# A change to a kernel

A Trainium2 kernel in Tile. Each change is traced through the code before it is run; then its result is given, and at the end why.

## The inputs

From the reference program:

~~~python
kernel_name = 'mk_pixart_seq_d2_seqx_r4_0e4c78'
~~~

The reference program's inputs, by name, type and shape:

~~~text
x: float32 [4, 512, 256]
cond_1024: float32 [4, 256]
ctx_1024: float32 [4, 64, 256]
mask_BxS2_bf0: bool [4, 64]
L0_xcond_ada_w: float32 [256, 1536]
L0_xcond_ada_b: float32 [1536]
L0_xcond_qkv_w: float32 [256, 768]
L0_xcond_qkv_b: float32 [768]
L0_xcond_sa_proj_w: float32 [256, 256]
L0_xcond_sa_proj_b: float32 [256]
L0_xcond_q_w: float32 [256, 256]
L0_xcond_q_b: float32 [256]
L0_xcond_kv_w: float32 [256, 512]
L0_xcond_kv_b: float32 [512]
L0_xcond_ca_proj_w: float32 [256, 256]
L0_xcond_ca_proj_b: float32 [256]
L0_xcond_fc1_w: float32 [256, 1024]
L0_xcond_fc1_b: float32 [1024]
L0_xcond_fc2_w: float32 [1024, 256]
L0_xcond_fc2_b: float32 [256]
L1_xcond_W_mod: float32 [256, 1536]
L1_xcond_b_mod: float32 [1536]
L1_xcond_W_qkv: float32 [256, 768]
L1_xcond_b_qkv: float32 [768]
L1_xcond_W_proj: float32 [256, 256]
L1_xcond_b_proj: float32 [256]
L1_xcond_W_qc: float32 [256, 256]
L1_xcond_b_qc: float32 [256]
L1_xcond_W_kvc: float32 [256, 512]
L1_xcond_b_kvc: float32 [512]
L1_xcond_W_cproj: float32 [256, 256]
L1_xcond_b_cproj: float32 [256]
L1_xcond_W_mlp1: float32 [256, 1024]
L1_xcond_b_mlp1: float32 [1024]
L1_xcond_W_mlp2: float32 [1024, 256]
L1_xcond_b_mlp2: float32 [256]
~~~

## The kernel

This version passes the check below. Lines that stand in the diff are not repeated here, as marked.

~~~python
from contextlib import ExitStack, nullcontext
import concourse.bass as bass
import concourse.tile as tile
from concourse import mybir
from concourse.masks import make_identity
from concourse._compat import with_exitstack
F32 = mybir.dt.float32
F32R = mybir.dt.float32r
I32 = mybir.dt.int32
AF = mybir.ActivationFunctionType
ALU = mybir.AluOpType
AX = mybir.AxisListType
PSUM = bass.MemoryType.PSUM
B, N, D, S, DF = 4, 512, 256, 64, 1024
NT = N // 128
EPS = 1e-6
SCALE = 0.25
BIG = 1e30
def rowb(ap, n=128):
    return ap.unsqueeze(0).broadcast_to([n, ap.shape[-1]])
def raw(ap):
    return ap.bitcast(F32)
class Stream:
    def __init__(self, gen, ahead=None):
        self.gen, self.used, self.done, self.ahead = gen, 0.0, False, ahead
    def step(self):
        try:
            with self.ahead() if self.ahead else nullcontext():
                self.used += next(self.gen) or 1.0
        except StopIteration:
            self.done = True
def side_by_side(*streams):
    live = [[s, s.used, q, r] for s, q, r in streams if not s.done]
    while live:
        e = min(live, key=lambda e: (e[0].used - e[1]) / (e[2] * e[3]))
        s, start, quota, _ = e
        if s.used - start >= quota - 1e-6:
            live.remove(e)
            continue
        s.step()
        if s.done:
            live.remove(e)
def run(gen):
    for _ in gen:
        pass
@with_exitstack
def tile_pixart2(ctx: ExitStack, tc: tile.TileContext, a: dict, out: bass.AP):
    nc = tc.nc
    pe, dve, act, pool, sp = nc.tensor, nc.vector, nc.scalar, nc.gpsimd, nc.sync
    const = ctx.enter_context(tc.tile_pool(name="const", bufs=1))
    wts = ctx.enter_context(tc.tile_pool(name="wts", bufs=1))
    work = ctx.enter_context(tc.tile_pool(name="work", bufs=2))
    psum = ctx.enter_context(tc.tile_pool(name="psum", bufs=2, space=PSUM))
    dram = ctx.enter_context(tc.tile_pool(name="dram", bufs=2, space=bass.MemoryType.DRAM))
    def bank(name, tag):
        return psum.tile([128, 512], F32, name=name, tag=tag, bufs=2 if tag in ("S", "ST") else 1)
# ... lines 57 to 64 stand in the diff
    condT = const.tile([128, 2, B], F32, name="condT")
    siluT = const.tile([128, 2, B], F32, name="siluT")
    one1 = const.tile([1, 128], F32R, name="one1")
    keep = const.tile([128, B], F32, name="keep")
    pair = const.tile([128, 32], F32, name="pair")
    pool.memset(pair, 0.0)
    for u in range(2):
        pool.memset(pair[64 * u:64 * u + 64, 16 * u:16 * u + 16], 1.0)
    mrow = const.tile([1, B * S], F32R, name="mrow")
    Qs = [const.tile([128, 2, 512], F32R, name=f"Qs{i}") for i in range(NQ)]
    Ks = [const.tile([128, 2, 512], F32R, name=f"Ks{i}") for i in range(NQ)]
    Kd = [dram.tile([128, 2, 2, B * S], F32, name=f"Kd{l}", bufs=1) for l in range(2)]
    Vd = [dram.tile([B, 128, 8, 32], F32, name=f"Vd{l}", bufs=1) for l in range(2)]
    L0 = dict(pre="L0_xcond_", mod="ada_w", modb="ada_b", qkv="qkv_w", qkvb="qkv_b", sp="sa_proj_w", spb="sa_proj_b",
              q="q_w", qb="q_b", kv="kv_w", kvb="kv_b", cp="ca_proj_w", cpb="ca_proj_b",
              f1="fc1_w", f1b="fc1_b", f2="fc2_w", f2b="fc2_b", lnctx=False, mask=True, gelu=AF.Gelu)
    L1 = dict(pre="L1_xcond_", mod="W_mod", modb="b_mod", qkv="W_qkv", qkvb="b_qkv", sp="W_proj", spb="b_proj",
              q="W_qc", qb="b_qc", kv="W_kvc", kvb="b_kvc", cp="W_cproj", cpb="b_cproj",
              f1="W_mlp1", f1b="b_mlp1", f2="W_mlp2", f2b="b_mlp2", lnctx=True, mask=False, gelu=AF.Gelu_apprx_tanh)
    LAY = (L0, L1)
    def inp(l, k):
        return a[LAY[l]["pre"] + LAY[l][k]]
    latest = []
    def split_into(wh, wl, src, ncol, nm, tag):
        nk = wh.shape[1]
        if ncol <= 256:
            pieces = [(slice(c, c + 2), slice(0, ncol)) for c in range(0, nk, 2)]
        else:
            pieces = [(slice(c, c + 1), slice(f, min(ncol, f + 512))) for f in range(0, ncol, 512) for c in range(nk)]
        for i, (cs, fs) in enumerate(pieces):
            shape = [cs.stop - cs.start, fs.stop - fs.start]
            stg = work.tile([128] + shape, F32, name=f"stg{nm}{i}", tag=tag, bufs=TB[tag])
            sp.dma_start(out=stg, in_=src[:, cs, fs])
            dve.tensor_copy(wh[:, cs, fs], stg)
            pool.tensor_tensor(wl[:, cs, fs], stg, raw(wh[:, cs, fs]), ALU.subtract)
            yield
    def load_split(l, key, nk, ncol, tag):
        wh = wts.tile([128, nk, ncol], F32R, name=f"{key}H{l}", tag=f"{key}H")
        wl = wts.tile([128, nk, ncol], F32R, name=f"{key}L{l}", tag=f"{key}L")
        W[l][key] = wh, wl
        yield from split_into(wh, wl, inp(l, key).rearrange("(c p) f -> p c f", p=128), ncol, f"{key}{l}", tag)
    def load_cols(l, key, n):
        t = wts.tile([128, n], F32, name=f"{key}c{l}", tag=f"{key}c")
        sp.dma_start(out=t, in_=inp(l, key).rearrange("(j p) -> p j", p=128))
        return t
    def load_row(l, key, lo, hi):
        t = wts.tile([128, hi - lo], F32, name=f"{key}r{l}", tag=f"{key}r")
        sp.dma_start(out=t, in_=rowb(inp(l, key)[lo:hi]))
        return t
    W = [dict(m={}), dict(m={})]
    def load_qkv(l, tag):
        W[l]["qkvbc"] = load_cols(l, "qkvb", 6)
# ... lines 117 to 123 stand in the diff
        yield from load_split(l, "q", 2, D, tag)
    def load_cp(l, tag):
        W[l]["cpbr"] = load_row(l, "cpb", 0, D)
        yield from load_split(l, "cp", 2, D, tag)
    def load_f1(l, tag):
# ... lines 129 to 135 stand in the diff
        for i, ((lh, ll), (rh, rl)) in enumerate(zip(lhs, rhs)):
            pe.matmul(out=out, lhsT=lh, rhs=rh, start=start and i == 0, stop=False)
            pe.matmul(out=out, lhsT=lh, rhs=rl, start=False, stop=False)
            pe.matmul(out=out, lhsT=ll, rhs=rh, start=False, stop=stop and i == n - 1)
    def tchunks(T, lo, hi):
        return [(T[:, 0, c, lo:hi], T[:, 1, c, lo:hi]) for c in range(2)]
    def wchunks(w, lo, hi):
        return [(w[0][:, c, lo:hi], w[1][:, c, lo:hi]) for c in range(w[0].shape[1])]
    def mod_cols(l, names):
        w = inp(l, "mod").rearrange("(c p) f -> p c f", p=128)
        m = W[l]["m"]
        if "mb" not in m:
            m["mb"] = load_cols(l, "modb", 12)
        mb = m["mb"]
        for name in names:
            i = dict(sh_a=0, s1_a=1, sh_m=3, s1_m=4)[name]
            wt = work.tile([128, 2, 256], F32, name=f"mw{l}{i}", tag="g1", bufs=TB["g1"])
            sp.dma_start(out=wt, in_=w[:, :, i * 256:(i + 1) * 256])
            t = wts.tile([128, 2, B], F32, name=f"{name}{l}", tag=f"{name}{l}")
            ps = bank(f"modp{l}{i}", "h1")
            for j in range(2):
                for c in range(2):
                    pe.matmul(out=ps[:, j * 4:j * 4 + 4], lhsT=wt[:, c, j * 128:(j + 1) * 128], rhs=siluT[:, c, :],
                              start=c == 0, stop=c == 1)
            for j in range(2):
                if name[1] == "1":
                    dve.tensor_scalar(t[:, j, :], ps[:, j * 4:j * 4 + 4], mb[:, 2 * i + j:2 * i + j + 1], 1.0, ALU.add, ALU.add)
                else:
                    dve.tensor_scalar(t[:, j, :], ps[:, j * 4:j * 4 + 4], mb[:, 2 * i + j:2 * i + j + 1], None, ALU.add)
            m[name] = t
# ... lines 166 to 172 stand in the diff
            for c in range(2):
# ... lines 174 to 182 stand in the diff
        st = work.tile([128, n, 6], F32, name=f"st{nm}", tag="st" + tg)
        mv = work.tile([128, n, 2], F32, name=f"mv{nm}", tag="mv" + tg)
        for t in range(n):
            dve.bn_stats(st[:, t, :], xt[:, t, :])
            dve.bn_aggr(mv[:, t, :], st[:, t, :])
        ve = work.tile([128, n], F32, name=f"ve{nm}", tag="ve" + tg)
        pool.tensor_scalar(ve, mv[:, :, 1], EPS, None, ALU.add)
        rs = work.tile([128, n], F32, name=f"rs{nm}", tag="rs" + tg)
        pool.tensor_tensor(rs, ve, mhalf[:, 0:n], ALU.pow)
        for t in range(n):
            dve.tensor_scalar(out[:, t, :], xt[:, t, :], mv[:, t, 0:1], rs[:, t:t + 1], ALU.subtract, ALU.mult)
    def turn2(ps, rows):
        for c in range(2):
            for t in range(2):
                pe.transpose(ps[:, c * 256 + t * 128:c * 256 + (t + 1) * 128], rows[:, t, c * 128:(c + 1) * 128], ident)
        return ps.rearrange("p (c n) -> p c n", c=2)
    def parts(H, L, y, lo=pool):
        dve.tensor_copy(H, y)
        lo.tensor_tensor(L, y, raw(H), ALU.subtract)
    def modulated(T, at, pt, b, sh, s1, nm, tag, lo=pool):
        y = work.tile([128, 2, 256], F32, name=f"y{nm}", tag=tag, bufs=TB[tag])
        for c in range(2):
            act.activation(y[:, c, :], pt[:, c, :], AF.Identity, bias=sh[:, c, b:b + 1], scale=s1[:, c, b:b + 1])
# ... lines 206 to 212 stand in the diff
            return bank(name, tags[nb[0] % len(tags)])
        l, b, nm = job.l, job.b, f"a{job.n}"
        m = W[l]["m"]
        w, bc = W[l]["qkv"], W[l]["qkvbc"]
        T = work.tile([128, 2, 2, 512], F32R, name=f"T{nm}", tag="T", bufs=1)
        for hf in range(2):
            xn = work.tile([128, 2, D], F32, name=f"xn{nm}{hf}", tag="xp", bufs=TB["xp"])
            ln_rows(xn, x[b][:, 2 * hf:2 * hf + 2, :], 2, f"{nm}{hf}", "p")
            yield 1
            pt = turn2(pbank(f"lnp{nm}{hf}"), xn)
            modulated(T, hf * 256, pt, b, m["sh_a"], m["s1_a"], f"{nm}{hf}", "xp", lo)
            yield 1
        job.qd = dram.tile([256, 3, 512], F32R, name=f"qd{job.n}", tag="qd", bufs=4)
        job.kd = dram.tile([256, 3, 512], F32R, name=f"kd{job.n}", tag="kd", bufs=4)
        Tc = tchunks(T, 0, 512)
        for j in range(2):
            for k, dst in ((0, job.qd), (2, job.kd)):
                un = f"{'qk'[k // 2]}{nm}{j}"
                ps = pbank(f"pr{un}")
                prods(ps, wchunks(w, (k + j) * 128, (k + j + 1) * 128), Tc)
                y = work.tile([128, 512], F32, name=f"y{un}", tag="xp", bufs=TB["xp"])
                act.activation(y, ps, AF.Identity, bias=bc[:, k + j:k + j + 1])
                cmp = work.tile([128, 2, 512], F32R, name=f"cmp{un}", tag="cmp", bufs=NC)
                parts(cmp[:, 0, :], cmp[:, 1, :], y, lo)
                put_rows(dst, cmp, j, k == 0)
                yield 6
        for t2 in range(2):
            ps = pbank(f"vp{nm}{t2}")
            for i in range(2):
                t = 2 * t2 + i
                prods(ps[:, i * 256:(i + 1) * 256], tchunks(T, t * 128, (t + 1) * 128), wchunks(w, 512, 768))
            for i in range(2):
                if 1 < job.n < B:
                    v = work.tile([128, 16, 17], F32, name=f"V{nm}{2 * t2 + i}", tag="xp", bufs=TB["xp"])
                else:
                    v = work.tile([128, 16, 17], F32, name=f"V{nm}{2 * t2 + i}", tag="V", bufs=8)
                pool.memset(v[:, :, 16:17], 1.0)
                r = lambda ap: ap.rearrange("p (h d) -> p h d", d=16)
                dve.tensor_tensor(v[:, :, 0:16], r(ps[:, i * 256:(i + 1) * 256]), r(W[l]["bv"]), ALU.add)
                if 1 < job.n < B:
                    vd = dram.tile([128, 16 * 17], F32, name=f"Vs{nm}{2 * t2 + i}", bufs=1)
                    sp.dma_start(out=vd, in_=v.rearrange("p h d -> p (h d)"))
                    v = vd
                job.V.append(v)
            yield 6
    def put_rows(dst, cmp, j, is_q):
        d = dst[128 * j:128 * j + 128]
        if is_q:
            sp.dma_start(out=raw(d[:, 0:2, :]), in_=raw(cmp))
            sp.dma_start(out=raw(d[:, 2, :]), in_=raw(cmp[:, 0, :]))
        else:
            sp.dma_start(out=raw(d[:, 0:2, :]), in_=raw(cmp[:, 0, :]).unsqueeze(1).broadcast_to([128, 2, 512]))
            sp.dma_start(out=raw(d[:, 2, :]), in_=raw(cmp[:, 1, :]))
    def stack(job, qd):
        n = (4 * job.n + qd) % NQ
        for dst, src in ((Qs[n], job.qd), (Ks[n], job.kd)):
            v = src.rearrange("(q i p r) g n -> q p (r g) i n", q=4, i=2, p=2)
            for par in range(2):
                ins = sp.dma_start(out=raw(dst[64 * par:64 * par + 48, :, :]), in_=raw(v[qd, par])).ins
        latest[:] = [ins]
        job.QK[qd] = (Qs[n], Ks[n])
    def self_pass1(job, qd):
        nm = f"s{job.n}_{qd}"
        Q, K = job.QK[qd]
        mx = work.tile([128, 16], F32, name=f"mx{nm}", tag="mx")
        for i in range(2):
            for qt in range(4):
                for par in range(2):
                    r = 64 * par
                    s = bank(f"S{nm}{i}{par}{qt}", "S")
                    pe.matmul(out=s, lhsT=Q[r:r + 62, i, qt * 128:(qt + 1) * 128], rhs=K[r:r + 62, i, :], start=True, stop=True)
                    k = par * 8 + i * 4 + qt
                    dve.tensor_reduce(mx[:, k:k + 1], s, AX.X, ALU.max, negate=True)
                    yield 1
        mhl = work.tile([128, 2, 2, 8], F32R, name=f"mhl{nm}", tag="mhl")
        mp = mx.rearrange("p (r k) -> p r k", r=2)
        dve.tensor_copy(mhl[:, :, 0, :], mp)
        dve.tensor_tensor(mhl[:, :, 1, :], mp, raw(mhl[:, :, 0, :]), ALU.subtract)
        pm = bank(f"pm{nm}", "S")
        pe.transpose(pm[0:32, 0:128], raw(mhl).rearrange("p r u k -> p (r u k)"), ident)
        mr = work.tile([32, 128], F32R, name=f"mr{nm}", tag="mr", bufs=1)
        act.copy(mr, pm[0:32, 0:128])
        for par in range(2):
            r = 64 * par + 62
            ins = sp.dma_start(out=raw(Q[r:r + 2, :, :]), in_=raw(mr[16 * par:16 * par + 16, :])).ins
        latest[:] = [ins]
        yield 1
    def self_pass2(job, qd):
        nm = f"t{job.n}_{qd}"
        Q, K = job.QK[qd]
        for kt in range(4):
            P = []
            for g in range(4):
                i, par = g // 2, g % 2
                r = 64 * par
                st = bank(f"ST{nm}{kt}{g}", "ST")
                pe.matmul(out=st, lhsT=K[r:r + 64, i, kt * 128:(kt + 1) * 128], rhs=Q[r:r + 64, i, :], start=True, stop=True)
                p = work.tile([128, 512], F32, name=f"P{nm}{kt}{g}", tag="P", bufs=NP)
                e = act.activation(p, st, AF.Exp, scale=SCALE).ins
                P.append(p)
                yield 1
            for g in range(4):
                mm = pe.matmul(out=pv[32 * g:32 * g + 17, :], lhsT=job.V[kt][:, 4 * qd + g, :], rhs=P[g], start=kt == 0, stop=kt == 3).ins
                if g == 0:
                    tc.add_manual_dep(mm, e.name, mybir.DependencyInfo(mybir.DependencyClass.Sync, mybir.DependencyReason.DATA),
                                      reason="side by side")
            yield 4
        oraw = work.tile([128, 512], F32, name=f"or{nm}", tag="oraw", bufs=1)
        act.copy(oraw, pv)
        pt = bank(f"op{nm}", "ST")
        for qt in range(4):
            pe.transpose(pt[:, qt * 128:(qt + 1) * 128], oraw[:, qt * 128:(qt + 1) * 128], ident)
        rl = work.tile([128, 4, 4, 1], F32, name=f"rl{nm}", tag="rl")
        lv = pt.rearrange("p (t g c) -> p t g c", t=4, g=4)
        dve.reciprocal(rl, lv[:, :, :, 16:17])
        ov = job.otok.rearrange("p t (q g d) -> p t q g d", q=4, g=4)
# ... lines 329 to 450 stand in the diff
                yield 2
            if i >= 1:
                turn(units[i - 1])
                yield 1
# ... lines 455 to 477 stand in the diff
            for i in range(2):
# ... lines 479 to 502 stand in the diff
        kt = work.tile([128, 2, 2, 512], F32R, name=f"kvT{l}", tag="G", bufs=1)
# ... lines 504 to 510 stand in the diff
        cv = a["ctx_1024"].rearrange("(i b) s d -> i b s d", b=2)
        for i in range(2):
            for bb in range(2):
# ... lines 514 to 520 stand in the diff
            pd = pt[:, c, :].rearrange("p (b s) -> p b s", b=B)
            for u in range(2):
                act.copy(Td[:, 0, c, :, u, :], pd)
                dve.tensor_tensor(Td[:, 1, c, :, u, :], pd, raw(Td[:, 0, c, :, u, :]), ALU.subtract)
        yield
        tk = [(Td[:, 0, c, :, 0, :], Td[:, 1, c, :, 0, :]) for c in range(2)]
        for j in range(2):
            ps = bank(f"kcp{nm}{j}", "h0")[:, 0:256]
            prods(ps, wchunks(kvw, j * 128, (j + 1) * 128), tk)
            y = work.tile([128, 2, 256], F32, name=f"kcy{nm}{j}", tag="g0", bufs=TB["g0"])
            act.activation(y[:, 0, :], ps, AF.Identity, bias=kvbc[:, j:j + 1])
            kc = work.tile([128, 2, 256], F32R, name=f"kcs{nm}{j}", tag="kc", bufs=1)
            parts(kc[:, 0, :], kc[:, 1, :], y[:, 0, :])
            sp.dma_start(out=Kd[l][:, j], in_=raw(kc))
            yield
        for b in range(B):
            ps = bank(f"vcp{nm}{b}", "h0")
            prods(ps[:, 0:256], [(T[:, 0, c, b * 128:(b + 1) * 128], T[:, 1, c, b * 128:(b + 1) * 128]) for c in range(2)],
                  wchunks(kvw, 256, 512))
            vt = work.tile([128, 8, 32], F32, name=f"vt{nm}{b}", tag="Vc", bufs=1)
            pool.memset(vt, 0.0)
            r = lambda ap: ap.rearrange("p (i u d) -> p i u d", u=2, d=16)
            for u in range(2):
                us = slice(64 * u, 64 * u + 64)
                dve.tensor_tensor(vt[us, :, 16 * u:16 * u + 16], r(ps[us, 0:256])[:, :, u, :], r(bvc[us])[:, :, u, :], ALU.add)
            sp.dma_start(out=Vd[l][b], in_=vt)
            yield
    sp.dma_start(out=x[0], in_=a["x"][0].rearrange("(t p) d -> p t d", p=128))
    for c in range(2):
        sp.dma_start(out=condT[:, c, :], in_=a["cond_1024"][:, c * 128:(c + 1) * 128].rearrange("b p -> p b"))
    act.activation(siluT, condT, AF.Silu)
# ... lines 552 to 558 stand in the diff
    for t, e in zip(Qs + Ks, [dve, dve, pool] * 2):
        e.memset(raw(t), 0.0)
    dve.memset(pv, 0.0)
# ... lines 562 to 568 stand in the diff
    mc = const.tile([128, B], I32, name="mc")
# ... lines 570 to 582 stand in the diff
            sp.dma_start(out=x[b], in_=a["x"][b].rearrange("(t p) d -> p t d", p=128))
            yield
        yield from mod_rows(0)
        yield from load_sp(0, "g1")
        yield from cross_prep(0)
        yield from load_q(0, "g1")
        yield from load_cp(0, "g1")
        yield from mod_cols(0, ("sh_m", "s1_m"))
        yield from load_f1(0, "g1")
        yield from load_f2(0, "g1")
# ... lines 593 to 609 stand in the diff
            beside.append((Stream(prepare(), None), QZ))
        if n == 0:
            early = (c for k in range(1, B) for c in pre(jobs[k], PTAGS))
            beside.append((Stream(early, lead(PP, n)), QE))
        elif n + 1 < B:
            for t in range(4):
                v = work.tile([128, 16, 17], F32, name=f"V{n + 1}_{t}", tag="V", bufs=8)
                sp.dma_start(out=v.rearrange("p h d -> p (h d)"), in_=jobs[n + 1].V[t])
                jobs[n + 1].V[t] = v
        elif n + 1 < NJ:
# ... lines 620 to 648 stand in the diff
def kernel(**inputs):
    import numpy as _np
    import concourse.bacc as _bacc
    import concourse.tile as _tile
    from concourse import mybir as _mybir
    from concourse.bass_utils import run_bass_kernel_spmd as _run
    nc = _bacc.Bacc("TRN2", target_bir_lowering=False, num_devices=1)
    arrays, args = {}, {}
    for name, v in inputs.items():
        v = _np.ascontiguousarray(v)
        if v.dtype.kind == "b":
            wide = _np.zeros(v.shape + (4,), _np.uint8)
            wide[..., 0] = v.view(_np.uint8)
            v = wide.view(_np.int32)[..., 0]
        arrays[f"in_{name}_dram"] = v
        args[name] = nc.dram_tensor(f"in_{name}_dram", v.shape, _mybir.dt.from_np(v.dtype), kind="ExternalInput").ap()
    outs = []
    for i, (shape, dtype) in enumerate(_OUTS):
        dt = _mybir.dt.from_np(_np.dtype(dtype))
        outs.append(nc.dram_tensor(f"out_{i}_dram", shape, dt, kind="ExternalOutput").ap())
    with _tile.TileContext(nc, schedule_with_timeline_sim=True) as tc:
        tile_pixart2(tc, args, outs[0])
    r = _run(nc, [arrays], core_ids=[0])
    return r.results[0]["out_0_dram"]
~~~

## The check

Each version is built for the chip and then run in the instruction-level simulator with its race detector on. The run must end, and the outputs must be finite and agree with the reference within bounds. A version can fail by a data race, a semaphore race, a deadlock, NaN or inf, wrong values, a read of memory that it has not written, or a refusal by the build. The simulator fills memory that was never written with NaN and refuses most reads of bytes that still belong to an earlier tile. Tile gives a tile its slot at its first write; tiles of one tag take their slots in the order in which the code first writes them, while other ready work may be reordered; a deadlock over slots is found when the kernel is built.

## Change 1, to the kernel above

~~~diff
--- before.py
+++ after.py
@@ -57,8 +57,7 @@
     pv = bank("pv", "pv")
     ident = const.tile([128, 128], F32, name="ident")
     make_identity(nc, ident)
-    blk = const.tile([128, 8], F32, name="blk")
-    dve.tensor_reduce(blk, ident.rearrange("p (h r) -> p h r", h=8), AX.X, ALU.add)
+    Kb = const.tile([128, 2, 2, 512], F32R, name="Kb")
     mhalf = const.tile([128, 4], F32, name="mhalf")
     pool.memset(mhalf, -0.5)
     x = [const.tile([128, NT, D], F32, name=f"x{b}") for b in range(B)]
@@ -117,7 +116,6 @@
         W[l]["bv"] = load_row(l, "qkvb", 512, 768)
         yield from load_split(l, "qkv", 2, 768, tag)
     def load_sp(l, tag):
-        W[l]["spbr"] = load_row(l, "spb", 0, D)
         yield from load_split(l, "sp", 2, D, tag)
     def load_q(l, tag):
         W[l]["qbc"] = load_cols(l, "qb", 2)
@@ -129,7 +127,6 @@
         W[l]["f1bc"] = load_cols(l, "f1b", 8)
         yield from load_split(l, "f1", 2, DF, tag)
     def load_f2(l, tag):
-        W[l]["f2br"] = load_row(l, "f2b", 0, D)
         yield from load_split(l, "f2", 8, D, tag)
     def prods(out, lhs, rhs, start=True, stop=True):
         n = len(lhs)
@@ -166,7 +163,7 @@
             yield
     def mod_rows(l):
         w = inp(l, "mod").rearrange("(c p) f -> p c f", p=128)
-        for name, i in (("g_a", 2), ("g_m", 5)):
+        for name, i, bias in (("g_a", 2, "spb"), ("g_m", 5, "f2b")):
             wt = work.tile([128, 2, 256], F32, name=f"mw{l}{i}", tag="g1", bufs=TB["g1"])
             sp.dma_start(out=wt, in_=w[:, :, i * 256:(i + 1) * 256])
             ps = bank(f"modp{l}{i}", "h1")
@@ -174,9 +171,11 @@
                 pe.matmul(out=ps[0:B, 0:256], lhsT=siluT[:, c, :], rhs=wt[:, c, :], start=c == 0, stop=c == 1)
             bt = work.tile([B, 2, 256], F32, name=f"mgb{l}{i}", tag="g1", bufs=TB["g1"])
             sp.dma_start(out=bt[:, 0, :], in_=rowb(inp(l, "modb")[i * 256:(i + 1) * 256], B))
-            dve.tensor_tensor(bt[:, 1, :], ps[0:B, 0:256], bt[:, 0, :], ALU.add)
-            gd = dram.tile([B, 256], F32, name=f"{name}d{l}", tag=f"{name}d{l}", bufs=1)
-            sp.dma_start(out=gd, in_=bt[:, 1, :])
+            sp.dma_start(out=bt[:, 1, :], in_=rowb(inp(l, bias), B))
+            dve.tensor_tensor(bt[:, 0, :], ps[0:B, 0:256], bt[:, 0, :], ALU.add)
+            dve.tensor_tensor(bt[:, 1, :], bt[:, 0, :], bt[:, 1, :], ALU.mult)
+            gd = dram.tile([B, 512], F32, name=f"{name}d{l}", tag=f"{name}d{l}", bufs=1)
+            sp.dma_start(out=gd, in_=bt.rearrange("b u d -> b (u d)"))
             W[l]["m"][name] = gd
             yield
     def ln_rows(out, xt, n, nm, tg):
@@ -206,7 +205,7 @@
         parts(T[:, 0, :, at:at + 256], T[:, 1, :, at:at + 256], y, lo)
     class Job:
         pass
-    def pre(job, tags=("mq",), lo=pool):
+    def pre(job, tags=("h0",), lo=pool):
         nb = [0]
         def pbank(name):
             nb[0] += 1
@@ -329,122 +328,134 @@
         dve.tensor_tensor(ov[:, :, qd], lv[:, :, :, 0:16], rl.broadcast_to([128, 4, 4, 16]), ALU.mult)
         yield 1
     def gate_row(l, name, b, nm):
-        g = work.tile([128, D], F32, name=f"{name}{nm}", tag=name, bufs=1)
-        sp.dma_start(out=g, in_=W[l]["m"][name][b:b + 1, :].broadcast_to([128, D]))
+        g = work.tile([128, 2, D], F32, name=f"{name}{nm}", tag=name, bufs=1)
+        sp.dma_start(out=g.rearrange("p u d -> p (u d)"), in_=W[l]["m"][name][b:b + 1, :].broadcast_to([128, 2 * D]))
         return g
     def cross_keys(job):
         l, b, nm = job.l, job.b, f"x{job.n}"
-        kc = work.tile([128, 2, 2, 1, S], F32, name=f"kc{nm}", tag="kc", bufs=1)
-        sp.dma_start(out=kc[:, :, :, 0, :], in_=Kd[l][:, :, :, b * S:(b + 1) * S])
+        for g in range(8):
+            rows = slice(16 * g, 16 * g + 16)
+            sp.dma_start(out=raw(Kb[rows, :, :, S * g:S * (g + 1)]), in_=Kd[l][rows, :, :, b * S:(b + 1) * S])
         job.Vc = work.tile([128, 8, 32], F32, name=f"Vc{nm}", tag="Vc", bufs=1)
         sp.dma_start(out=job.Vc, in_=Vd[l][b])
-        job.Kb = work.tile([128, 2, 2, 512], F32R, name=f"Kb{nm}", tag="Kb", bufs=1)
-        for j in range(2):
-            for h in range(2):
-                pool.tensor_tensor(job.Kb[:, j, h].rearrange("p (g k) -> p g k", g=8), kc[:, j, h].broadcast_to([128, 8, S]),
-                                   blk.unsqueeze(2).broadcast_to([128, 8, S]), ALU.mult)
-    def post(job, hf, tags):
-        l, b, nm = job.l, job.b, f"p{job.n}_{hf}_"
-        w, m = W[l], W[l]["m"]
-        sx = x[b][:, 2 * hf:2 * hf + 2, :]
-        g, nb = f"g{hf}", [0]
-        def hbank(name):
-            nb[0] += 1
-            return bank(name, tags[nb[0] % len(tags)])
-        def new_T(un):
-            return work.tile([128, 2, 2, 256], F32R, name=f"T{un}{nm}", tag=f"T{hf}", bufs=1)
-        def tmp(un, shape=(2, 256)):
-            return work.tile([128] + list(shape), F32, name=f"{un}{nm}", tag=g, bufs=TB[g])
-        def next_weights(load):
-            if l == 0 and b == B - 1:
+    class Half:
+        def __init__(self, job, hf, lane, nm):
+            self.tags, self.g, self.tT, self.bT, self.tO = lane
+            self.job, self.hf, self.nm, self.nb = job, hf, f"{nm}{job.n}_{hf}_", 0
+            self.sx = x[job.b][:, 2 * hf:2 * hf + 2, :]
+        def bank(self, name):
+            self.nb += 1
+            return bank(f"{name}{self.nm}", self.tags[self.nb % len(self.tags)])
+        def T(self, un):
+            return work.tile([128, 2, 2, 256], F32R, name=f"T{un}{self.nm}", tag=self.tT, bufs=self.bT)
+        def tmp(self, un, shape=(2, 256)):
+            return work.tile([128] + list(shape), F32, name=f"{un}{self.nm}", tag=self.g, bufs=TB[self.g])
+        def next_weights(self, load):
+            job = self.job
+            if job.l == 0 and job.b == B - 1:
                 job.used[load] = job.used.get(load, 0) + 1
                 if job.used[load] == 2:
-                    run(load(1, g))
-        def rows_T(rows, un):
-            T = new_T(un)
-            pt = turn2(hbank(f"tp{un}{nm}"), rows)
+                    run(load(1, self.g))
+        def rows_T(self, rows, un):
+            T = self.T(un)
+            pt = turn2(self.bank(f"tp{un}"), rows)
             act.copy(T[:, 0], pt)
             dve.tensor_tensor(T[:, 1], pt, raw(T[:, 0]), ALU.subtract)
             return T
-        def project(T, wk, un):
-            ps = hbank(f"{un}{nm}")
+        def project(self, T, wk, un):
+            ps = self.bank(un)
             for i in range(2):
                 prods(ps[:, i * 256:(i + 1) * 256], tchunks(T, i * 128, (i + 1) * 128), wchunks(wk, 0, D))
             return ps.rearrange("p (t d) -> p t d", t=2)
-        def add_gated(ps, bias, gate, un):
-            t = tmp(f"gt{un}")
-            dve.tensor_tensor(t, ps, bias.unsqueeze(1).broadcast_to([128, 2, D]), ALU.add)
-            pool.tensor_tensor(t, t, gate.unsqueeze(1).broadcast_to([128, 2, D]), ALU.mult)
-            pool.tensor_tensor(sx, sx, t, ALU.add)
+        def gate(self, name):
+            g = gate_row(self.job.l, name, self.job.b, self.nm)
+            pool.tensor_tensor(self.sx, self.sx, g[:, 1:2, :].broadcast_to([128, 2, D]), ALU.add)
+            return g[:, 0:1, :].broadcast_to([128, 2, D])
+        def add_gated(self, ps, gate, un):
+            t = self.tmp(f"gt{un}")
+            dve.tensor_tensor(t, ps, gate, ALU.mult)
+            for i in range(2):
+                fast(self.job).tensor_tensor(self.sx[:, i, :], self.sx[:, i, :], t[:, i, :], ALU.add)
+    def fast(job):
+        return dve if job.n == NJ - 1 else pool
+    def stage_a(job, hf, lane, laneq):
+        o, oq = Half(job, hf, lane, "p"), Half(job, hf, laneq, "p")
+        l, b, nm, w, sx = job.l, job.b, o.nm, W[job.l], o.sx
+        gate = o.gate("g_a")
+        T = o.rows_T(job.otok[:, 2 * hf:2 * hf + 2, :], "o")
+        yield 1
+        o.add_gated(o.project(T, w["sp"], "sp"), gate, "a")
+        yield 3
+        o.next_weights(load_sp)
         if hf == 0:
-            job.g_a = gate_row(l, "g_a", b, nm)
             cross_keys(job)
-        T = rows_T(job.otok[:, 2 * hf:2 * hf + 2, :], "o")
-        yield 1
-        add_gated(project(T, w["sp"], "sp"), w["spbr"], job.g_a, "a")
-        yield 3
-        next_weights(load_sp)
-        xn = tmp("xc")
-        ln_rows(xn, sx, 2, f"c{nm}", g)
-        yield 1
-        T = rows_T(xn, "c")
-        pool.tensor_tensor(sx, sx, w["cpbr"].unsqueeze(1).broadcast_to([128, 2, D]), ALU.add)
-        yield 1
-        ps = hbank(f"qc{nm}").rearrange("p (j n) -> p j n", j=2)
-        y = tmp("yq")
+        xn = o.tmp("xc")
+        ln_rows(xn, sx, 2, f"c{nm}", o.g)
+        yield 1
+        T = o.rows_T(xn, "c")
+        yield 1
+        ps = o.bank("qc").rearrange("p (j n) -> p j n", j=2)
+        y = o.tmp("yq")
         for j in range(2):
             prods(ps[:, j, :], wchunks(w["q"], j * 128, (j + 1) * 128), tchunks(T, 0, 256))
         for j in range(2):
             act.activation(y[:, j, :], ps[:, j, :], AF.Identity, bias=w["qbc"][:, j:j + 1])
-        Q = work.tile([128, 2, 2, 256], F32R, name=f"Q{nm}", tag=f"T{hf}", bufs=1)
-        parts(Q[:, 0], Q[:, 1], y)
+        job.Q[hf] = Q = oq.T("q")
+        parts(Q[:, 0], Q[:, 1], y, fast(job))
+        o.next_weights(load_q)
+        job.done["a", hf] = True
         yield 3
-        next_weights(load_q)
-        oT = work.tile([128, 2, 256], F32, name=f"oT{nm}", tag=f"oT{hf}", bufs=1)
+    def stage_b(job, hf, lane):
+        while ("a", hf) not in job.done:
+            lanes["a"].step()
+        o = Half(job, hf, lane, "p")
+        l, b, nm, w, sx, Q = job.l, job.b, o.nm, W[job.l], o.sx, job.Q[hf]
+        pool.tensor_tensor(sx, sx, w["cpbr"].unsqueeze(1).broadcast_to([128, 2, D]), ALU.add)
+        oT = work.tile([128, 2, 256], F32, name=f"oT{nm}", tag=o.tO, bufs=1)
         units = [(qt, j) for qt in range(2) for j in range(2)]
         E, Pt = {}, {}
         def scores(u):
             qt, j = u
             un = f"{nm}{qt}{j}"
-            s = hbank(f"cS{un}")
+            s = o.bank(f"cS{qt}{j}")
             qh, ql = (Q[:, h, j, qt * 128:(qt + 1) * 128] for h in range(2))
             masked = LAY[l]["mask"]
             sv = s.rearrange("p (h k) -> p h k", h=8)
-            pe.matmul(out=s, lhsT=qh, rhs=job.Kb[:, j, 0], start=True, stop=False)
-            pe.matmul(out=s, lhsT=qh, rhs=job.Kb[:, j, 1], start=False, stop=False)
-            pe.matmul(out=s, lhsT=ql, rhs=job.Kb[:, j, 0], start=False, stop=not masked)
+            pe.matmul(out=s, lhsT=qh, rhs=Kb[:, j, 0], start=True, stop=False)
+            pe.matmul(out=s, lhsT=qh, rhs=Kb[:, j, 1], start=False, stop=False)
+            pe.matmul(out=s, lhsT=ql, rhs=Kb[:, j, 0], start=False, stop=not masked)
             if masked:
                 pe.matmul(out=sv, lhsT=one1, rhs=mrow[:, b * S:(b + 1) * S].unsqueeze(1).broadcast_to([1, 8, S]),
                           start=False, stop=True)
-            mx = work.tile([128, 8], F32, name=f"mxx{un}", tag="mx" + g)
+            mx = work.tile([128, 8], F32, name=f"mxx{un}", tag="mx" + o.g)
             dve.tensor_reduce(mx, sv, AX.X, ALU.max)
-            e = tmp(f"E{un}", (8, S))
+            e = o.tmp(f"E{qt}{j}", (8, S))
             dve.tensor_tensor(e, sv, mx.unsqueeze(2).broadcast_to([128, 8, S]), ALU.subtract)
             act.activation(e, e, AF.Exp, scale=SCALE)
             E[u] = e
         def turn(u):
             un = f"{nm}{u[0]}{u[1]}"
             ef = E.pop(u).rearrange("p h k -> p (h k)")
-            pt = hbank(f"cT{un}")
+            pt = o.bank(f"cT{u[0]}{u[1]}")
             for i in range(4):
                 pe.transpose(pt[:, i * 128:(i + 1) * 128], ef[:, i * 128:(i + 1) * 128], ident)
-            p = tmp(f"cP{un}", (512,))
+            p = o.tmp(f"cP{u[0]}{u[1]}", (512,))
             if LAY[l]["mask"]:
                 act.mul(p, pt, keep[:, b:b + 1])
             else:
                 act.copy(p, pt)
             Pt[u] = p
         def values(qt):
-            o = hbank(f"cO{nm}{qt}").rearrange("p (v j n) -> p v j n", v=2, j=2)
+            ov = o.bank(f"cO{qt}").rearrange("p (v j n) -> p v j n", v=2, j=2)
             for j in range(2):
                 p = Pt.pop((qt, j))
                 for v in range(2):
                     for i in range(4):
-                        pe.matmul(out=o[32 * i:32 * i + 32, v, j, :], lhsT=pair if v else job.Vc[:, 4 * j + i, :],
+                        pe.matmul(out=ov[32 * i:32 * i + 32, v, j, :], lhsT=pair if v else job.Vc[:, 4 * j + i, :],
                                   rhs=p[:, i * 128:(i + 1) * 128], start=True, stop=True)
             rl = work.tile([128, 2, 128], F32, name=f"rlx{nm}{qt}", tag="rlx", bufs=1)
-            dve.reciprocal(rl, o[:, 1])
-            dve.tensor_tensor(oT[:, :, qt * 128:(qt + 1) * 128], o[:, 0], rl, ALU.mult)
+            dve.reciprocal(rl, ov[:, 1])
+            dve.tensor_tensor(oT[:, :, qt * 128:(qt + 1) * 128], ov[:, 0], rl, ALU.mult)
         for i in range(len(units) + 1):
             if i < len(units):
                 scores(units[i])
@@ -455,23 +466,28 @@
                 if i % 2 == 0:
                     values(units[i - 1][0])
                     yield 2
-        T = new_T("x")
-        parts(T[:, 0], T[:, 1], oT)
-        yield 1
-        dve.tensor_tensor(sx, project(T, w["cp"], "cp"), sx, ALU.add)
+        T = o.T("x")
+        parts(T[:, 0], T[:, 1], oT, fast(job))
+        yield 1
+        dve.tensor_tensor(sx, o.project(T, w["cp"], "cp"), sx, ALU.add)
+        o.next_weights(load_cp)
+        job.done["b", hf] = True
         yield 3
-        next_weights(load_cp)
-        if hf == 0:
-            job.g_m = gate_row(l, "g_m", b, nm)
-        xn = tmp("xm")
-        ln_rows(xn, sx, 2, f"m{nm}", g)
-        yield 1
-        T = new_T("m")
-        modulated(T, 0, turn2(hbank(f"tpm{nm}"), xn), b, m["sh_m"], m["s1_m"], f"m{nm}", g)
-        yield 1
-        G = work.tile([128, 8, 256], F32, name=f"G{nm}", tag="T" if hf else "G", bufs=1)
+    def stage_c(job, hf, lane):
+        while ("b", hf) not in job.done:
+            lanes["b"].step()
+        o = Half(job, hf, lane, "b")
+        l, b, nm, w, m = job.l, job.b, o.nm, W[job.l], W[job.l]["m"]
+        xn = o.tmp("xm")
+        ln_rows(xn, o.sx, 2, f"m{nm}", o.g)
+        gate = o.gate("g_m")
+        yield 1
+        T = o.T("m")
+        modulated(T, 0, turn2(o.bank("tpm"), xn), b, m["sh_m"], m["s1_m"], f"m{nm}", o.g, fast(job))
+        yield 1
+        G = work.tile([128, 8, 256], F32, name=f"G{nm}", tag=o.tO, bufs=1)
         for f2 in range(4):
-            ps = hbank(f"f1{nm}{f2}")
+            ps = o.bank(f"f1{f2}")
             for i in range(2):
                 f = 2 * f2 + i
                 prods(ps[:, i * 256:(i + 1) * 256], wchunks(w["f1"], f * 128, (f + 1) * 128), tchunks(T, 0, 256))
@@ -479,24 +495,24 @@
                 f = 2 * f2 + i
                 act.activation(G[:, f, :], ps[:, i * 256:(i + 1) * 256], AF.Identity, bias=w["f1bc"][:, f:f + 1])
             yield 3
-        next_weights(load_f1)
+        o.next_weights(load_f1)
         act.activation(G, G, LAY[l]["gelu"])
-        ps = hbank(f"f2{nm}")
+        ps = o.bank("f2")
         for f2 in range(4):
             fs = slice(2 * f2, 2 * f2 + 2)
-            H = work.tile([128, 2, 256], F32R, name=f"H{nm}{f2}", tag=f"H{hf}", bufs=HB)
-            L = work.tile([128, 2, 256], F32R, name=f"L{nm}{f2}", tag=f"L{hf}", bufs=HB)
-            parts(H, L, G[:, fs, :], dve if f2 in FD else pool)
+            H = work.tile([128, 2, 256], F32R, name=f"H{nm}{f2}", tag="H", bufs=HB)
+            L = work.tile([128, 2, 256], F32R, name=f"L{nm}{f2}", tag="L", bufs=HB)
+            parts(H, L, G[:, fs, :], dve if f2 in FD else fast(job))
             for i in range(2):
                 prods(ps[:, i * 256:(i + 1) * 256],
                       [(H[:, u, i * 128:(i + 1) * 128], L[:, u, i * 128:(i + 1) * 128]) for u in range(2)],
                       [(w["f2"][0][:, 2 * f2 + u, :], w["f2"][1][:, 2 * f2 + u, :]) for u in range(2)],
                       start=f2 == 0 and i == 0, stop=f2 == 3 and i == 1)
             yield 3
-        add_gated(ps.rearrange("p (t d) -> p t d", t=2), w["f2br"], job.g_m, "m")
+        o.add_gated(ps.rearrange("p (t d) -> p t d", t=2), gate, "m")
         if l == 1:
-            sp.dma_start(out=out[b].rearrange("(t p) d -> p t d", p=128)[:, 2 * hf:2 * hf + 2, :], in_=sx)
-        next_weights(load_f2)
+            sp.dma_start(out=out[b].rearrange("(t p) d -> p t d", p=128)[:, 2 * hf:2 * hf + 2, :], in_=o.sx)
+        o.next_weights(load_f2)
         yield 1
     def cross_prep(l):
         nm = f"k{l}"
@@ -504,7 +520,7 @@
         kvw = (kt[:, 0], kt[:, 1])
         yield from split_into(kt[:, 0], kt[:, 1], inp(l, "kv").rearrange("(c p) f -> p c f", p=128), 512, f"kv{l}", "g0")
         kvbc = load_cols(l, "kvb", 4)
-        bvc = work.tile([128, D], F32, name=f"bvc{l}", tag="oT0", bufs=1)
+        bvc = work.tile([128, D], F32, name=f"bvc{l}", tag="oT", bufs=1)
         sp.dma_start(out=bvc, in_=rowb(inp(l, "kvb")[256:512]))
         yield
         ct = work.tile([128, 2, D], F32, name=f"ctx{l}", tag="g0", bufs=TB["g0"])
@@ -514,7 +530,7 @@
                 sp.dma_start(out=ct[64 * bb:64 * bb + 64, i, :], in_=cv[i, bb])
         if LAY[l]["lnctx"]:
             ln_rows(ct, ct, 2, nm, "g0")
-        T = work.tile([128, 2, 2, 512], F32R, name=f"T{nm}", tag="Kb", bufs=1)
+        T = Kb
         Td = T.rearrange("p h c (b u s) -> p h c b u s", b=B, u=2)
         pt = turn2(bank(f"ctp{nm}", "h0"), ct)
         for c in range(2):
@@ -552,7 +568,7 @@
     run(mod_cols(0, ("sh_a", "s1_a")))
     run(load_qkv(0, "g0"))
     sp.dma_start(out=x[1], in_=a["x"][1].rearrange("(t p) d -> p t d", p=128))
-    ones = work.tile([2, 8, 128], F32R, name="ones", tag="otok", bufs=1)
+    ones = work.tile([2, 8, 128], F32R, name="ones", tag="otok", bufs=2)
     pool.memset(raw(ones), 1.0)
     pool.memset(raw(one1), 1.0)
     o2 = raw(ones).rearrange("p a b -> p (a b)").rearrange("p (i n) -> p i n", i=2)
@@ -562,7 +578,7 @@
     for t in Ks:
         for par in range(2):
             sp.dma_start(out=raw(t[64 * par + 62:64 * par + 64, :, :]), in_=o2)
-    mu = work.tile([1, B * S], I32, name="mu", tag="oT1", bufs=1)
+    mu = work.tile([1, B * S], I32, name="mu", tag="oT", bufs=1)
     msk = a["mask_BxS2_bf0"]
     sp.dma_start(out=mu, in_=msk.rearrange("b s -> (b s)").unsqueeze(0))
     pool.tensor_scalar(mrow, mu, -BIG, None, ALU.mult)
@@ -570,13 +586,12 @@
     for u in range(2):
         sp.dma_start(out=mc[64 * u:64 * u + 64, :], in_=msk.rearrange("b s -> s b"))
     pool.tensor_scalar(keep, mc, -1.0, 1.0, ALU.mult, ALU.add)
-    jobs = []
+    jobs, NJ = [], 2 * B
     for n in range(2 * B):
         j = Job()
         j.n, j.l, j.b = n, n // B, n % B
-        j.V, j.QK, j.used = [], {}, {}
+        j.V, j.QK, j.used, j.Q, j.done = [], {}, {}, {}, {}
         jobs.append(j)
-    NJ = len(jobs)
     NS = 4 * NJ
     def prepare():
         for b in range(2, B):
@@ -593,17 +608,26 @@
         yield from mod_cols(1, ("sh_a", "s1_a", "sh_m", "s1_m"))
         yield from mod_rows(1)
         yield from cross_prep(1)
+        pool.memset(raw(Kb), 0.0)
     def lead(p, n):
         o = p[n] if isinstance(p, (list, tuple)) else p
         return (lambda: tc.high_priority(offset=o)) if o else None
     def quad(s):
         return jobs[s // 4], s % 4
-    run(pre(jobs[0], ["mq", "S", "ST"], dve))
+    run(pre(jobs[0], ["h0", "S", "ST"], dve))
     stack(jobs[0], 0)
     stack(jobs[0], 1)
     first = Stream((c for s in range(NS) for c in self_pass1(*quad(s))), lead(P1, 0))
     while first.used < 17 + AHEAD:
         first.step()
+    halves = [(j, k) for j in jobs for k in range(2)][:-1]
+    lanes = dict(a=Stream(c for j, k in halves for c in stage_a(j, k, LA, LB)),
+                 b=Stream(c for j, k in halves for c in stage_b(j, k, LB)),
+                 c=Stream(c for j, k in halves for c in stage_c(j, k, LC)))
+    def due(n, f):
+        h = 2 * (n - 1)
+        db, dc = (DB, DC) if n < NJ - 1 else (DB + (DB7 - DB) * f, DC + (DC7 - DC) * f)
+        return dict(a=9 * (h + min(2, 2 * f * SA)), b=20 * (h + 2 * f - db), c=27 * (h + 2 * f - dc))
     for n in range(NJ + 1):
         beside = []
         if n == 0:
@@ -620,29 +644,35 @@
             if n + 1 == B:
                 run(load_qkv(1, "xp"))
             beside.append((Stream(pre(jobs[n + 1]), lead(PP, n)), QP))
-        if n >= 1:
-            end = n == NJ
-            beside.append((Stream(post(jobs[n - 1], 0, TAIL[0] if end else ["h0"]), lead(PH, n)), QH))
-            beside.append((Stream(post(jobs[n - 1], 1, TAIL[1] if end else ["h1"]), lead(PH, n)), QH))
         if n == NJ:
-            side_by_side(*[(st, 1e9, 1.0) for st, _ in beside])
+            last = jobs[-1]
+            t = Stream(c for g in (stage_a(last, 1, LA2, LB2), stage_b(last, 1, LB2), stage_c(last, 1, LC2)) for c in g)
+            LA[0][:], LB[0][:], LC[0][:] = TA, TB_, TC
+            side_by_side((t, 1e9, 1.0), *[(st, 1e9, r) for st, r in zip(lanes.values(), RT)])
             break
         job = jobs[n]
-        job.otok = work.tile([128, NT, D], F32, name=f"ot{n}", tag="otok", bufs=1)
+        job.otok = work.tile([128, NT, D], F32, name=f"ot{n}", tag="otok", bufs=2)
         for u in range(4):
             s = 4 * n + u
             steps = [(Stream(self_pass2(job, u), lead(P2, n)), 33.0, 1.0)]
             if s + 2 < NS:
                 stack(*quad(s + 2))
             steps.append((first, 17.0, 1.0))
+            if n >= 1:
+                to = due(n, (u + 1) / 4)
+                steps += [(st, to[k] - st.used, 1.0) for k, st in lanes.items() if to[k] > st.used]
             side_by_side(*steps, *[(st, q / 4 if u < 3 else 1e9, q / 4e9 if u == 3 else 1.0) for st, q in beside])
-TB = dict(g0=3, g1=3, xp=3)
-TAIL = (["h0", "mq", "S"], ["h1", "ST"])
-NQ, NP, HB, NC = 3, 4, 2, 1
+TB = dict(g0=2, gb=3, g1=2, xp=3)
+LA, LB, LC = (["h0"], "g0", "Ta", 1, None), (["h2"], "gb", "Q", 2, "oT"), (["h1"], "g1", "Tc", 1, "G")
+LA2, LB2, LC2 = (["h0", "ST"], "xp", "cmp", 1, None), (["h0", "ST"], "xp", "Q", 2, "kc"), (["h0", "ST"], "xp", "cmp", 1, "T")
+TA, TB_, TC = ["h0", "S"], ["h2", "S"], ["h1", "S"]
+RT = (1.0, 1.0, 1.0)
+SA, DB, DC, DB7, DC7 = 1.3, 0.8, 1.8, 0.5, 1.0
+NQ, NP, HB, NC = 3, 4, 1, 1
 FD = (1, 3)
 P1, P2, PP, PH = 0, 0, 0, 0
-QP, QH, QE, QZ = 80.0, 50.0, 200.0, 80.0
-PTAGS = ("mq",)
+QP, QE, QZ = 80.0, 200.0, 80.0
+PTAGS = ("h0",)
 AHEAD = 0
 _INS = None
 _OUTS = [((4, 512, 256), "float32")]
~~~

### Trace

1. The hunks, in order.
 - `blk` is removed and a const `Kb` [128,2,2,512] F32R is added.
 - `load_sp` and `load_f2` lose `spbr` and `f2br`.
 - `mod_rows` also stores gate*bias, and its DRAM row becomes [B,512].
 - The `pre` default bank moves from `mq` to `h0`.
 - `gate_row` returns [128,2,D].
 - `cross_keys` sends eight DMAs into the diagonal blocks of `Kb`.
 - `post` is split into `stage_a/b/c` over `Half`, with tags Ta, Q(2), Tc, oT, G, H, L, gb and bank h2.
 - `cross_prep` uses `T = Kb`, and `bvc` and `mu` use tag oT. `ones` and `otok` get bufs=2.
 - `prepare` ends with a memset of `Kb`.
 - The main loop steps three persistent lanes by `due`, and the tail uses LA2, LB2, LC2.

2. PSUM. The tags are S(2), ST(2), pv, h0, h1, h2, which makes 8 banks. `mq` is gone from the `pre` default, the first `run(pre(...))`, `PTAGS` and the tail. The bank count closes.

3. Bias algebra. The old form was (ps+bias)*g. Now `bt[:, 0]` = g and `bt[:, 1]` = g*bias. `gate()` adds `g[:, 1:2, :]` to `sx`, and `add_gated` multiplies PSUM by `g[:, 0:1, :]` on VectorE. The row is 512 wide on both sides. In stage_c the LN reads `sx` before the gate add, so its input is unchanged. In stage_a the LN comes after both adds, as before. GpSimd gets SBUF operands only.

4. `Kb` contents. Are the off-diagonal blocks zero? Both `cross_prep` calls fill `Kb` with context. `prepare` runs layer 0, then layer 1, then `pool.memset(raw(Kb), 0.0)`. At n=0, u=3 its quota is 1e9, so it is fully emitted before any `cross_keys`. Block g takes rows 16g..16g+15 and columns 64g..64g+63, the same map as the old `blk`. Later jobs overwrite the same blocks. The source and destination are both [16,2,2,64]. This closes.

5. `Kb` is one persistent tile, so emission order decides which keys a matmul reads. Can lane a emit `cross_keys` for job n-1 before lane b has emitted the last `scores` of job n-2?
 - Lane a counts per half: 1,4,5,6,9. `cross_keys` is in the step from 4 to 5.
 - Lane b counts: 2,4,5,7,8,10,12,13,14,16,17,20. `scores(units[3])` is in the step from 10 to 12.
 - At n=2, u=0, a starts at 18 with target 9*2.65=23.85, quota 5.85. Lane b starts at 24 (relative 4) with target 34, quota 10.
 - Before `cross_keys` the fraction of a is 4/5.85=0.684. Before the last scores the fraction of b is 6/10=0.6.
 - `side_by_side` takes the minimum, so b emits scores 3 first and `cross_keys` follows. The DMAs then carry a write-after-read dependency on those matmuls.

6. Does this hold at other trips? For n=3..6, a ends each trip on 9(h+2) and b on relative 4, so the fractions are the same. At n=7, DB slides: at f=0.25, db=0.725, the quota of b is 11.5 and 6/11.5=0.52, still before 0.684. At n=8, b starts at 270, which is half 13, relative 10. Its first step emits scores 3, while a must first pass 1 and 4. The first step of lane c also forces b through half 13. In the last trip t reaches its scores after 9 units, and a has emitted `cross_keys` at 4. The order holds throughout.

7. `Vc` (bufs=1). Job n-1's tile is created while `values(1)` of job n-2 is still to be emitted. Its DMA waits for release by those matmuls, which need oT, gb and h2 and nothing from the new `Vc`. There is no cycle.

8. Tag Q has 2 slots and holds both Q and `T("x")`. If Q(h+2) were written before x(h), x(h) would wait for Q(h+1), whose scores stand behind project(h) on h2. Is that order emitted?
 - Q(h) is the first a step of u=1, x(h-1) comes later in u=1 (b at 16), Q(h+1) in u=2 at fraction 0.44, x(h) in u=3.
 - The sequence is Q(h), x(h-1), Q(h+1), x(h), Q(h+2), which two slots serve.
 - At n=7 Q(h+1) at 0.44 precedes x(h) at about 0.78, and the alternation stays.
 - In the tail x(13) comes first, then Q(15) and Q(14), then x(15) and x(14). Each Q is freed by its own scores.

9. Tag gb has 3 slots: E0,E1,P0,E2,P1,E3,P2,P3. E2 takes E0's slot, P1 takes E1's, E3 waits for `values(0)`, which needs P0 and P1 only. The h2 order S0,S1,T0,S2,T1,O0,S3 agrees.

10. Tail sharing. g_a: t writes first and its project on h0 is emitted before that of a. g_m: t waits for lane c's half 14, but its G, H and L do not need the gate, so lane c's H order is not held by it. H and L (1 slot) are freed by matmuls onto h1 for c and h0 for t. The tags kc, T and cmp match in size: 2048, 8192 and 4096 bytes.

11. Across layers. `pre(jobs[n+1])` in layer 1 reads x of job n-3. Lane c starts trip n at or past 27(h-1.8), so all halves through h-3 are emitted. Each `next_weights` call fires after the second use in its own lane. `otok` with two slots covers jobs n and n-1.

12. Space, bytes per partition.
 - wts: 57344 for the split weights, 192 columns, 2048 rows, 256 modulation = 59840.
 - const: 8192 Kb, 16384 x, 24576 Qs/Ks, 2336 small = 51488.
 - work: T 8192, xp 6144, cmp 4096, V 8704, P 8192, oraw 2048, mr 512, otok 8192, g0+gb+g1 14336, gates 4096, kc+Vc 3072, Ta+Q+Tc 16384, oT 2048, G 8192, rlx 1024, H+L 4096, mx+mhl+rl 512, stats with the new xp set 1408 = 101248.
 - The total is 212576 against about 212,800, so only some 200 bytes are left. The large swaps sum to 57344 before and after. It fits, narrowly.

13. Forced stepping. `stage_b` steps lane a and `stage_c` steps lane b, never their own generator. The last half is excluded from `halves` and t sets its own `done` keys. There is no endless loop.

14. Weighing. No fault was found. The riskiest new access is the overwrite of `Kb` in `cross_keys` while lane b lags. It is closed by `e = min(live, ...)` with 0.6 against 0.684, and by b's first step at n=8. The remaining risks are the narrow space margin and a slot order in the tail. The forecast is a pass.

Verdict before the run: it passes the check (chance of passing: 80 in 100).

### Result

The version passed the check.

## Why change 1 passed

A near version deadlocked:

~~~text
DeadlockException: Deadlock detected!
Tile g_ap7_0__11602 (needed by I-11603, InstDMACopy from kernel.py::332) is waiting for a slot of tag 'g_a' of pool 'work' (bufs=1); all of that tag's slots are held by g_ap7_1__11591.
Tile g_mb7_0__12046 (needed by I-12047, InstDMACopy from kernel.py::332) is waiting for a slot of tag 'g_m' of pool 'work' (bufs=1); all of that tag's slots are held by g_mb6_1__11516.
If the tiles on a line above must be live at the same time, raise bufs= for their tag or give some of them another tag.
  line 699, in kernel: with _tile.TileContext(nc, schedule_with_timeline_sim=True) as tc:
~~~

From that version to this one:

~~~diff
--- before.py
+++ after.py
@@ -394,5 +394,4 @@
         yield 1
         T = o.rows_T(xn, "c")
-        pool.tensor_tensor(sx, sx, w["cpbr"].unsqueeze(1).broadcast_to([128, 2, D]), ALU.add)
         yield 1
         ps = o.bank("qc").rearrange("p (j n) -> p j n", j=2)
@@ -412,4 +411,5 @@
         o = Half(job, hf, lane, "p")
         l, b, nm, w, sx, Q = job.l, job.b, o.nm, W[job.l], o.sx, job.Q[hf]
+        pool.tensor_tensor(sx, sx, w["cpbr"].unsqueeze(1).broadcast_to([128, 2, D]), ALU.add)
         oT = work.tile([128, 2, 256], F32, name=f"oT{nm}", tag=o.tO, bufs=1)
         units = [(qt, j) for qt in range(2) for j in range(2)]
@@ -668,5 +668,5 @@
 TA, TB_, TC = ["h0", "S"], ["h2", "S"], ["h1", "S"]
 RT = (1.0, 1.0, 1.0)
-SA, DB, DC, DB7, DC7 = 1.0, 0.6, 1.4, 0.3, 0.8
+SA, DB, DC, DB7, DC7 = 1.3, 0.8, 1.8, 0.5, 1.0
 NQ, NP, HB, NC = 3, 4, 1, 1
 FD = (1, 3)
~~~

The narrowest place is the start of the tail, where `t` and lane a share tag `g_a` (one slot) and bank `h0`. `t` steps first and takes `g_a` for 7_1; lane a then writes 7_0's gate tile. `t`'s `project` must reach `h0` before lane a's.

In the passing version `DB7, DC7 = 0.5, 1.0` leave b at 20·13.5 = 270 and c at 27·13 = 351. The tail's first b and c steps therefore carry b only to the end of its half 13 and start c's half 13. With equal `RT`, ties go to `t`, so its `project` comes before lane a's.

With 0.3 and 0.8, c's target is 356.4. It enters half 13 during trip 7, and its `while ("b", hf) not in job.done` drives b to 280. b's first tail step is then half 14, whose `while ("a", hf) not in job.done: lanes["a"].step()` emits all of a's half 14 after only one `t` step. `h0` goes to 7_0 while `g_a` is held by 7_1. 7_0's multiply needs its gate tile, 7_1's project needs `h0`, and they wait for each other.

That is the message's first line; the second is likely a follow-on. The deciding rule, from the check: tiles of one tag take slots in the order the code writes them. The moved `cpbr` add takes no slot.

On a chip. No chip run of this version is shown, and a pass in the simulator leaves that open.

The trace in hindsight. Step 10 decided it with "its project on h0 is emitted before that of a". That is true here, but it was asserted without stepping the tail. The order depends on b standing at 270 and c at 351, so that no forced step reaches half 14. Step 13 examined forced stepping only for endless loops, and step 14 ranked `Kb` above the tail slot order, which it left as a remaining risk. The `Kb` fractions 0.6 and 0.684 and the 212576-byte sum recount correctly. One figure in step 8 is false: at n=7 x(h) is not emitted at about 0.78. In u=2 lane c starts at 314 with quota 18.1 and enters half 12 at 324, fraction 10/18.1=0.55, and its `while` drives b through x(12) there. Q(13) at 0.44 still comes first, so the alternation that step 8 concludes holds. The result settles the doubts about space and the tail's slot order.

To carry over. Where generators share single-slot tags and banks and one can force another forward, step the hand-over by hand from the exact counters, and check that both resources are first written in the same order.
